# A change to a kernel

A Trainium2 kernel in raw Bass. Each change is traced through the code before it is run; then its result is given, and at the end why.

## The inputs

From the reference program:

~~~python
kernel_name = 'mk_adaln_d1_jaxref_r8_9651f8'
~~~

The reference program's inputs, by name, type and shape:

~~~text
L0_attn_x: float32 [16, 256, 128]
L0_attn_Wq: float32 [128, 128]
L0_attn_bq: float32 [128]
L0_attn_Wk: float32 [128, 128]
L0_attn_bk: float32 [128]
L0_attn_Wv: float32 [128, 128]
L0_attn_bv: float32 [128]
L0_attn_Wo: float32 [128, 128]
L0_attn_bo: float32 [128]
L0_attn_W1: float32 [128, 512]
L0_attn_b1: float32 [512]
L0_attn_W2: float32 [512, 128]
L0_attn_b2: float32 [128]
L0_attn_g1: float32 [128]
L0_attn_beta1: float32 [128]
L0_attn_g2: float32 [128]
L0_attn_beta2: float32 [128]
L0_ffn_W_r: float32 [128, 128]
L0_ffn_W_k: float32 [128, 128]
L0_ffn_W_v: float32 [128, 128]
L0_ffn_mu_r: float32 [128]
L0_ffn_mu_k: float32 [128]
L0_c: float32 [16, 128]
L0_wmod: float32 [128, 768]
~~~

## The kernel

This version passes the check below. Parts that the changes do not touch are left out, as marked.

~~~python
from contextlib import ExitStack
import numpy as np
import concourse.bass as bass
from concourse import mybir
F32 = mybir.dt.float32
BF16 = mybir.dt.bfloat16
ALU = mybir.AluOpType
ACT = mybir.ActivationFunctionType
S, L, D = 16, 256, 128
NC = L // 128
H, DH = 16, 8
# ... lines 12 to 21 stand in the diff
            return ctx.enter_context(nc.sbuf_tensor(name, shape, dt))
# ... lines 23 to 34 stand in the diff
        power = sb("power", [128, 3 * NC])
# ... lines 36 to 62 stand in the diff
        gm_rows = [sb(f"gm_rows{p}", [128, 3, D]) for p in range(2)]
        n1 = [sb(f"n1_{p}", [128, NC, D]) for p in range(2)]
        hT = [sb(f"hT{p}", [128, L]) for p in range(2)]
        exp_k = sb("exp_k", [128, NC, D])
        k_sb = sb("k_sb", [128, NC, D])
        exp_q = sb("exp_q", [128, L])
        qT = sb("qT", [128, L])
        a_sb = sb("a_sb", [128, D + 1])
        wv_mod = sb("wv_mod", [128, D])
# ... lines 72 to 77 left out
        attT = sb("attT", [128, L])
# ... lines 79 to 81 left out
        z1 = sb("z1", [128, NC, D])
        xb = sb("xb", [128, NC, D])
        x2 = [sb(f"x2_{p}", [128, NC, D]) for p in range(2)]
        n3 = sb("n3", [128, NC, D])
        keepT = sb("keepT", [128, 2, L])
        mixT = sb("mixT", [128, 2, L])
        tanh_r = sb("tanh_r", [128, NC, D])
        relu_k = sb("relu_k", [128, L])
        ksqT = sb("ksqT", [128, L])
        wv_gate = sb("wv_gate", [128, D])
        prod = sb("prod", [128, NC, D])
        out_sb = sb("out_sb", [128, NC, D])
        NORMS = ("n1", "ny", "z", "n3")
        chunks = {"n1": S * NC, "ny": NC, "z": NC, "n3": NC}
        stats = {n: sb(f"stats_{n}", [128, chunks[n], 6]) for n in NORMS}
# ... lines 97 to 112 stand in the diff
        (hT_ok, x1T_ok, expk_ok, expq_ok, attT_ok, hida_ok, hidb_ok, keep_ok, a_ok, tanh_ok, reluk_ok, ksq_ok) = map(
            sem, ("hT_ok x1T_ok expk_ok expq_ok attT_ok hida_ok hidb_ok keep_ok a_ok tanh_ok reluk_ok "
                 "ksq_ok").split())
        (n1_ok, ny_ok, n3_ok, k_ok, q_ok, wvm_ok, kvr_ok, den_ok, rden_ok, att_ok, z1_ok, x2_ok, mix_ok,
         prod_ok) = map(sem, ("n1_ok ny_ok n3_ok k_ok q_ok wvm_ok kvr_ok den_ok rden_ok att_ok z1_ok x2_ok mix_ok "
                              "prod_ok").split())
        stats_ok = {n: sem(f"stats_ok_{n}") for n in NORMS}
        mv_ok = {n: sem(f"mv_ok_{n}") for n in NORMS}
        s16_ok, kv_ok, xb_ok, wvg_ok, out_ok = map(sem, "s16_ok kv_ok xb_ok wvg_ok out_ok".split())
        vare_ok = {n: sem(f"vare_ok_{n}") for n in NORMS}
        rstd_ok = {n: sem(f"rstd_ok_{n}") for n in NORMS}
        x_dram = a["x"].rearrange("s (c p) d -> p (s c) d", p=128)
# ... lines 125 to 135 left out
        batches = [(0, 1), (1, 4), (4, 7), (7, 10), (10, 13), (13, 16)]
        def live(j, off):
            return not isinstance(j, int) or 0 <= off < S
        def need(eng, signal, count, most=S):
            if isinstance(count, int):
                count = min(count, most)
                if count <= 0:
                    return
            eng.wait_ge(signal, count)
        block = ctx.enter_context(nc.Block())
# ... lines 146 to 179 stand in the diff
                s = 2 * j + off
# ... lines 181 to 215 stand in the diff
                t = 2 * j + off
                sa, sb_, sd, sc = t, t - 1, t - 2, t - 4
                if live(j, off):
                    need(act, y_mm, sa - 1)
                    need(act, hT_mm, sa + 1)
                    nc.scalar.activation(hT[off % 2][:, :], banks[0][:, 0:L], ACT.Identity, scale=mod_col(CA, sa),
                                         bias=mod_col(SA, sa)).then_inc(hT_ok, 1)
                if live(j, off - 2):
                    need(act, x1T_mm, sd + 1)
                    nc.scalar.activation(x1T[:, :], banks[7][:, 0:L], ACT.Identity, scale=g1_col,
                                         bias=beta1_col).then_inc(x1T_ok, 1)
# ... lines 227 to 232 stand in the diff
                                                    scale=mod_col(KEEP + i, sc), bias=mod_col(SB, sc))
                    last.then_inc(keep_ok, 1)
                if live(j, off):
                    need(act, k_mm, sa + 1)
                    nc.scalar.activation(exp_k[:, :, :], chunked(banks[4]), ACT.Exp, bias=neg1[:, :]).then_inc(expk_ok, 1)
                    need(act, q_mm, sa + 1)
                    nc.scalar.activation(exp_q[:, :], banks[5][:, 0:L], ACT.Exp, bias=neg1[:, :]).then_inc(expq_ok, 1)
                if live(j, off - 2):
                    need(act, w1a_mm, sd + 1)
# ... lines 242 to 244 left out
                if live(j, off - 1):
                    need(act, attT_mm, sb_ + 1)
                    nc.scalar.activation(attT[:, :], banks[0][:, 0:L], ACT.Copy).then_inc(attT_ok, 1)
# ... lines 248 to 252 left out
                if live(j, off):
                    need(act, aks_mm, sa + 1)
                    nc.scalar.activation(a_sb[:, :], banks[3][:, 0:D + 1], ACT.Copy).then_inc(a_ok, 1)
                if live(j, off - 4):
                    need(act, kk_mm, sc + 1)
                    nc.scalar.activation(relu_k[:, :], banks[2][:, 0:L], ACT.Relu).then_inc(reluk_ok, 1)
# ... lines 259 to 262 left out
                    nc.scalar.activation(tanh_r[:, :, :], chunked(banks[4]), ACT.Tanh, scale=0.5).then_inc(tanh_ok, 1)
            steps(act, step)
        @block.gpsimd
        def _(pool):
            nc.gpsimd.memset(ident[:, :], 0.0).then_inc(const_pool, 1)
            nc.gpsimd.memset(headmask[:, :, :], 1.0).then_inc(const_pool, 1)
            pool.wait_ge(const_pool, 2)
            nc.gpsimd.affine_select(out=ident[:, :], in_=ident[:, :], compare_op=ALU.not_equal, fill=1.0, base=0,
                                    pattern=[[-1, 128]], channel_multiplier=1).then_inc(const_pool, 1)
            nc.gpsimd.affine_select(out=headmask[:, :, :], in_=headmask[:, :, :], compare_op=ALU.is_ge, fill=0.0,
                                    base=0, pattern=[[-DH, H], [0, DH]], channel_multiplier=1).then_inc(const_pool, 1)
# ... lines 274 to 280 stand in the diff
                need(pool, mv_ok[name], count)
                nc.gpsimd.tensor_tensor(vare[name][:, first:last], mv[name][:, first:last, 1], eps[:, 0:n],
                                        ALU.add).then_inc(vare_ok[name], 1)
                need(pool, vare_ok[name], count)
                nc.gpsimd.tensor_tensor(rstd[name][:, first:last], vare[name][:, first:last], power[:, 0:n],
                                        ALU.pow).then_inc(rstd_ok[name], 1)
            def batch_scale(i):
                norm_scale("n1", i + 1, NC * batches[i][0], NC * batches[i][1])
            batch_scale(0)
            batch_scale(1)
            def step(j, off):
                t = 2 * j + off
# ... lines 293 to 299 stand in the diff
                if live(j, off):
# ... lines 301 to 308 stand in the diff
                    need(pool, kvr_ok, sa + 1)
                    nc.gpsimd.tensor_tensor(kvs[:, 0:D], kv_raw[:, :], headmask[:, :, :].rearrange("p h d -> p (h d)"),
                                            ALU.mult).then_inc(kv_ok, 1)
                if live(j, off - 2):
# ... lines 313 to 319 stand in the diff
                    need(pool, stored, 16 * sc, 16 * S)
# ... lines 321 to 327 stand in the diff
            nc.vector.memset(ones[:, :], 1.0).then_inc(const_dve, 1)
            nc.vector.memset(neg1[:, :], -1.0).then_inc(const_dve, 1)
            nc.vector.memset(ones3[:, :], 1.0).then_inc(const_dve, 1)
            nc.vector.memset(eps[:, :], EPS_LN).then_inc(const_dve, 1)
            nc.vector.memset(power[:, :], -0.5).then_inc(const_dve, 1)
            def norm_stats(name, source, first=0, last=NC):
                for c in range(first, last):
                    ins = nc.vector.bn_stats(stats[name][:, c, :], source(c))
# ... lines 336 to 346 left out
            def batch_stats(i):
                first, last = NC * batches[i][0], NC * batches[i][1]
                norm_stats("n1", lambda c: x_all[:, c, :], first, last)
                dve.wait_ge(stats_ok["n1"], i + 1)
                norm_mv("n1", first, last)
            def normalise_x(j, off):
                for c in range(NC):
                    at = bass.ds(NC * (2 * j + off) + c, 1)
                    last = nc.vector.tensor_scalar(n1[off % 2][:, c, :], x_all[:, at, :].squeeze(1),
                                                   mv["n1"][:, at, 0], rstd["n1"][:, at], ALU.subtract, ALU.mult)
# ... lines 357 to 426 stand in the diff
                u = banks[1][:, 0:NC * (D + H)].rearrange("p (c e) -> p c e", c=NC)
                y = chunked(banks[1])
                z = chunked(banks[6])
                x2_p = x2[(off - 3) % 2]
# ... lines 431 to 469 stand in the diff
                    nc.vector.scalar_tensor_tensor(qT[:, :], exp_q[:, :], 1.0, banks[5][:, 0:L], ALU.min,
# ... lines 471 to 493 stand in the diff
                if live(j, off - 3):
                    need(dve, h2T_mm, sp_)
                    normalise("n3", n3, lambda c: x2_p[:, c, :], sp_ + 1, n3_ok)
                if live(j, off):
                    need(dve, a_ok, sa + 1)
                    need(dve, bv_in[off % 2], 16 * (j + off // 2 + 1), 16 * S)
                    need(dve, kv_mm, sa + 1)
                    nc.vector.scalar_tensor_tensor(kv_raw[:, :], bv_row[off % 2][:, :], ksum, banks[3][:, 0:D],
                                                   ALU.mult, ALU.add).then_inc(kvr_ok, 1)
                if live(j, off - 1):
                    normalise("ny", ny, lambda c: y[:, c, :], sb_ + 1, ny_ok)
                if live(j, off - 2):
                    need(dve, z_mm, sd + 1)
                    norm_stats("z", lambda c: z[:, c, :])
                    need(dve, stats_ok["z"], sd + 1)
                if live(j, off - 4):
                    need(dve, tanh_ok, sc + 1)
                    need(dve, out_ok, sc)
                    need(dve, v_mm, sc + 1)
                    nc.vector.scalar_tensor_tensor(prod[:, :, :], tanh_r[:, :, :], 1.0, chunked(banks[5]), ALU.add,
# ... lines 514 to 550 stand in the diff
                last.then_inc(signal, 1)
            def bias_into(bank, i):
                nc.tensor.matmul(chunked(bank), ones3[:, 0:128], bias_parts[:, i:i + 1, :].broadcast_to([3, NC, D]),
# ... lines 554 to 560 stand in the diff
                        last = nc.tensor.matmul(banks[6][:, c * D:(c + 1) * D], hid[:, f, c * 128:(c + 1) * 128], w2[:, f, :],
                                                start=False, stop=(f == FF - 1 and c == NC - 1))
                return last
            def step(j, off):
                t = 2 * j + off
                sa, sb_, sd, sc = t, t - 1, t - 2, t - 4
                if live(j, off):
# ... lines 568 to 573 stand in the diff
                    transpose_in(banks[7], ny, x1T_mm)
                if live(j, off - 4):
                    need(pe, n3_ok, sc + 1)
                    need(pe, reluk_ok, sc)
                    transpose_in(banks[2], n3, h2T_mm)
                if live(j, off - 1):
                    need(pe, s16_ok, sb_ + 1)
                    need(pe, kv_ok, sb_ + 1)
                    need(pe, q_ok, sb_ + 1)
                    need(pe, ny_ok, sb_)
# ... lines 584 to 587 left out
                if live(j, off):
                    need(pe, hT_ok, sa + 1)
                    need(pe, k_ok, sa)
                    need(pe, tanh_ok, sa - 4)
# ... lines 592 to 604 stand in the diff
                                                start=True, stop=True)
                    last.then_inc(w1a_mm, 1)
                    need(pe, z1_ok, sd)
                    for f in range(2):
                        last = nc.tensor.matmul(banks[6][:, f * L:(f + 1) * L], w1[:, (2 + f) * 128:(3 + f) * 128],
# ... lines 610 to 615 left out
                if live(j, off):
                    need(pe, k_ok, sa + 1)
                    need(pe, kvr_ok, sa)
                    for c in range(NC):
                        nc.tensor.matmul(banks[3][:, 0:D], n1[off % 2][:, c, :], k_sb[:, c, :], start=(c == 0),
                                         stop=(c == NC - 1))
                    for c in range(NC):
                        last = nc.tensor.matmul(banks[3][:, D:D + 1], k_sb[:, c, :], ones[:, :], start=(c == 0),
# ... lines 624 to 637 stand in the diff
                    for c in range(NC):
                        last = nc.tensor.matmul(banks[4][:, c * D:(c + 1) * D], mixT[:, 0, c * 128:(c + 1) * 128], wrT,
                                                start=True, stop=True)
                    last.then_inc(r_mm, 1)
                if live(j, off - 2):
                    need(pe, hidb_ok, sd + 1)
# ... lines 644 to 646 left out
                if live(j, off):
                    need(pe, a_ok, sa + 1)
                    need(pe, wvm_ok, sa + 1)
                    nc.tensor.matmul(banks[3][:, 0:D], a_sb[:, 0:D], wv_mod[:, :], start=True, stop=True).then_inc(kv_mm, 1)
                if live(j, off - 2):
                    feed_forward_out(0, 2)
                if live(j, off - 4):
                    need(pe, ksq_ok, sc + 1)
                    need(pe, wvg_ok, sc + 1)
                    need(pe, q_ok, sc + 5)
                    for c in range(NC):
                        last = nc.tensor.matmul(banks[5][:, c * D:(c + 1) * D], ksqT[:, c * 128:(c + 1) * 128], wv_gate[:, :],
                                                start=True, stop=True)
                    last.then_inc(v_mm, 1)
# ... lines 661 to 682 stand in the diff
~~~

## The check

Each version is built for the chip and then run in the instruction-level simulator with its race detector on. The run must end, and the outputs must be finite and agree with the reference within bounds. A version can fail by a data race, a semaphore race, a deadlock, NaN or inf, wrong values, a read of memory that it has not written, or a refusal by the build. The simulator fills memory that was never written with NaN and refuses most reads of bytes that still belong to an earlier tile. The race detector takes semaphore waits and drains, with what follows from them, as order. Queue order serves between TensorE's matmuls and transposes, except in the row-tile case below; on another engine it does not order a compute instruction's write after an earlier compute instruction's read, whatever the distance. It also counts as data races, when nothing orders them, two engines on one PSUM bank and 32-partition quadrant, reads included; two matmuls from different row tiles of one tiling mode into one bank and quadrant; and two Pool instructions in which different Q7 cores both read or both write the same 16 partitions, the cores being counted from each operand's start partition. A wait on an engine's compute instruction covers its earlier compute instructions. Most reads of SBUF or PSUM bytes last written under another tensor's name are refused, padding included.

## Change 1, to the kernel above

~~~diff
--- before.py
+++ after.py
@@ -12,10 +12,10 @@
 FF = 4
 EPS_ATTN = 1e-6
 EPS_LN = 1e-5
+WARM = 16
 STEPS_DEEP = 4
 CA, CB, SA, SB, MOVE, KEEP, FIRST, KINDS = 0, 1, 2, 3, 4, 6, 8, 10
-BV_ROW, G_ROW, GB_ROW, GATE_ROW = range(4)
-ROWS = ("bq", "g1", "beta1", "b1", "mu_r", "mu_k")
+G_ROW, GB_ROW, GATE_ROW = range(3)
 def build(nc, a, out, scratch):
     with ExitStack() as ctx:
         def sb(name, shape, dt=F32):
@@ -23,12 +23,14 @@
         def sem(name):
             return ctx.enter_context(nc.semaphore(name))
         banks = [ctx.enter_context(nc.psum_tensor(f"bank{i}", [128, 512], F32)) for i in range(8)]
-        wq, wk, wv, wo = (sb(n, [128, D]) for n in ("wq", "wk", "wv", "wo"))
-        w1 = sb("w1", [128, FF * 128])
-        w2 = sb("w2", [128, FF, D])
+        kqvo = sb("kqvo", [128, 4, D])
+        wk, wq, wv, wo = (kqvo[:, i, :] for i in range(4))
+        w12 = sb("w12", [128, 2, FF * 128])
+        w1, w2 = w12[:, 0, :], w12[:, 1, :].rearrange("p (f d) -> p f d", f=FF)
+        mix_w = sb("mix_w", [128, 3, D])
+        wrT, wkT, wvT = (mix_w[:, i, :] for i in range(3))
+        cols = sb("cols", [128, S + 8])
         wmod = sb("wmod", [128, 6 * D])
-        mix_w = sb("mix_w", [128, 3, D])
-        mix_wT = sb("mix_wT", [128, 3 * D])
         ident = sb("ident", [128, 128])
         ones = sb("ones", [128, 1])
         headmask = sb("headmask", [128, H, DH])
@@ -36,27 +38,21 @@
         eps = sb("eps", [128, 3 * NC])
         ones3 = sb("ones3", [3, L], BF16)
         neg1 = sb("neg1", [128, 1])
-        c_in = sb("c_in", [S, D])
         tanh_c = sb("tanh_c", [128, S])
         silu2 = sb("silu2", [128, S])
         siluT = sb("siluT", [128, S])
         modT = sb("modT", [128, KINDS, S])
-        vec_rows = sb("vec_rows", [8, 128])
-        vec_cols = sb("vec_cols", [128, 8])
         row_in = sb("row_in", [S, 3, D])
         gate_sign = sb("gate_sign", [S, 2, D])
         gate_pos = sb("gate_pos", [S, 2, D])
         gate_size = sb("gate_size", [S, 2, D])
         gates = sb("gates", [S, 2, D])
-        mod_rows = sb("mod_rows", [S, 4, D])
+        mod_rows = sb("mod_rows", [S, 3, D])
+        bv_rows = sb("bv_rows", [S, D])
         bias3 = sb("bias3", [3, 4, D])
-        part_hi = sb("part_hi", [3, 4, D], BF16)
-        part_mid = sb("part_mid", [3, 4, D], BF16)
-        part_lo = sb("part_lo", [3, 4, D], BF16)
-        rest1 = sb("rest1", [3, 4, D])
-        rest2 = sb("rest2", [3, 4, D])
-        pick1 = sb("pick1", [3, 4, D])
-        pick2 = sb("pick2", [3, 4, D])
+        part_mask = sb("part_mask", [3, 2])
+        high = [sb(f"high{i}", [3, 4, D], BF16) for i in range(2)]
+        rest = sb("rest", [3, 4, D])
         bias_parts = sb("bias_parts", [3, 4, D], BF16)
         x_all = sb("x_all", [128, S * NC, D])
         bv_row = [sb(f"bv_row{p}", [128, D]) for p in range(2)]
@@ -97,16 +93,18 @@
         mv = {n: sb(f"mv_{n}", [128, chunks[n], 2]) for n in NORMS}
         vare = {n: sb(f"vare_{n}", [128, chunks[n]]) for n in NORMS}
         rstd = {n: sb(f"rstd_{n}", [128, chunks[n]]) for n in NORMS}
-        x_in = [sem(f"x_in{i}") for i in range(4)]
-        c_loaded, wmod_loaded, vec_loaded, kq_loaded = map(sem, ("c_loaded", "wmod_loaded", "vec_loaded", "kq_loaded"))
-        wvo_loaded, w1_loaded, w2_loaded, mix_loaded = map(sem, ("wvo_loaded", "w1_loaded", "w2_loaded", "mix_loaded"))
-        row_loaded, bias_loaded, rows_stored = map(sem, ("row_loaded", "bias_loaded", "rows_stored"))
+        x_in = [sem(f"x_in{i}") for i in range(3)]
+        cols_loaded, wmod_loaded, kq_loaded = map(sem, ("cols_loaded", "wmod_loaded", "kq_loaded"))
+        wvo_loaded, w12_loaded, mix_loaded = map(sem, ("wvo_loaded", "w12_loaded", "mix_loaded"))
+        row_loaded, bias_loaded, bv_stored, rows_stored = map(sem, ("row_loaded", "bias_loaded", "bv_stored", "rows_stored"))
         bv_in = [sem(f"bv_in{p}") for p in range(2)]
         gm_in = [sem(f"gm_in{p}") for p in range(2)]
         stored = sem("stored")
         const_pool, const_dve = sem("const_pool"), sem("const_dve")
-        pe_setup, act_setup, dve_setup = sem("pe_setup"), sem("act_setup"), sem("dve_setup")
-        parts, shift_cols = sem("parts"), sem("shift_cols")
+        tanh_c_ok, silu_ok = sem("tanh_c_ok"), sem("silu_ok")
+        cols_mm, gates_mm, bv_mm = sem("cols_mm"), sem("gates_mm"), sem("bv_mm")
+        parts, cols_ok, bv_ok = sem("parts"), sem("cols_ok"), sem("bv_ok")
+        gate_ok, shift_cols = sem("gate_ok"), sem("shift_cols")
         (hT_mm, u_mm, x1T_mm, v_mm, k_mm, q_mm, attT_mm, w1a_mm, w1b_mm, h2T_mm, y_mm, aks_mm, z_mm, r_mm,
          kk_mm, kv_mm) = map(sem, ("hT_mm u_mm x1T_mm v_mm k_mm q_mm attT_mm w1a_mm w1b_mm h2T_mm y_mm aks_mm "
                                    "z_mm r_mm kk_mm kv_mm").split())
@@ -146,34 +144,27 @@
         @block.sync
         def _(sp):
             sp.dma_start(x_all[:, 0:NC, :], x_dram[:, 0:NC, :]).then_inc(x_in[0], 16)
-            sp.dma_start(wmod[:, :], a["wmod"]).then_inc(wmod_loaded, 16)
-            sp.dma_start(wk[:, :], a["Wk"]).then_inc(kq_loaded, 16)
-            sp.dma_start(wq[:, :], a["Wq"]).then_inc(kq_loaded, 16)
-            sp.dma_start(x_all[:, NC:2 * NC, :], x_dram[:, NC:2 * NC, :]).then_inc(x_in[1], 16)
-            sp.dma_start(wv[:, :], a["Wv"]).then_inc(wvo_loaded, 16)
-            sp.dma_start(wo[:, :], a["Wo"]).then_inc(wvo_loaded, 16)
-            sp.dma_start(x_all[:, 2 * NC:4 * NC, :], x_dram[:, 2 * NC:4 * NC, :]).then_inc(x_in[2], 16)
-            sp.dma_start(w1[:, :], a["W1"]).then_inc(w1_loaded, 16)
-            sp.dma_start(w2[:, :, :], a["W2"].rearrange("(f p) d -> p f d", p=128)).then_inc(w2_loaded, 16)
-            for i, name in enumerate(("W_r", "W_k", "W_v")):
-                sp.dma_start(mix_w[:, i, :], a[name]).then_inc(mix_loaded, 16)
-            sp.dma_start(x_all[:, 4 * NC:, :], x_dram[:, 4 * NC:, :]).then_inc(x_in[3], 16)
-            sp.wait_ge(dve_setup, 8)
-            sp.dma_start(scratch, mod_rows[:, :, :]).then_inc(rows_stored, 16)
-            sp.wait_ge(rows_stored, 16)
+            sp.dma_start(kqvo[:, 0:2, :], a["kqvo"][:, 0:2, :]).then_inc(kq_loaded, 16)
+            sp.dma_start(kqvo[:, 2:4, :], a["kqvo"][:, 2:4, :]).then_inc(wvo_loaded, 16)
+            sp.dma_start(x_all[:, NC:4 * NC, :], x_dram[:, NC:4 * NC, :]).then_inc(x_in[1], 16)
+            sp.dma_start(w12[:, :, :], a["w12"]).then_inc(w12_loaded, 16)
+            sp.dma_start(x_all[:, 4 * NC:, :], x_dram[:, 4 * NC:, :]).then_inc(x_in[2], 16)
+            sp.wait_ge(bv_ok, 1)
+            sp.dma_start(scratch["bv"], bv_rows[:, :]).then_inc(bv_stored, 16)
+            sp.wait_ge(bv_stored, 16)
             def load_bv(j, off):
                 if not live(j, off):
                     return
                 s, p = 2 * j + off, off % 2
                 need(sp, kvr_ok, s - 1)
-                sp.dma_start(bv_row[p][:, :], scratch[bass.ds(s, 1), BV_ROW, :].broadcast_to([128, D])).then_inc(bv_in[p], 16)
+                sp.dma_start(bv_row[p][:, :], scratch["bv"][bass.ds(s, 1), :].broadcast_to([128, D])).then_inc(bv_in[p], 16)
             def load_gm(j, off):
                 if not live(j, off):
                     return
                 s, p = 2 * j + off, off % 2
                 need(sp, wvg_ok, s - 1)
                 sp.dma_start(gm_rows[p][:, :, :],
-                             scratch[bass.ds(s, 1), G_ROW:, :].broadcast_to([128, 3, D])).then_inc(gm_in[p], 16)
+                             scratch["rows"][bass.ds(s, 1), :, :].broadcast_to([128, 3, D])).then_inc(gm_in[p], 16)
             def store(j, off):
                 if not live(j, off):
                     return
@@ -181,35 +172,28 @@
                 need(sp, out_ok, s + 1)
                 sp.dma_start(out_dram[bass.ds(s, 1), :, :, :].squeeze(0), out_sb[:, :, :]).then_inc(stored, 16)
             load_bv(0, 0)
+            load_bv(0, 1)
+            sp.wait_ge(gate_ok, 4)
+            sp.dma_start(scratch["rows"], mod_rows[:, :, :]).then_inc(rows_stored, 16)
+            sp.wait_ge(rows_stored, 16)
             def step(j, off):
-                load_bv(j, off + 1)
+                if not isinstance(j, int) or off > 0:
+                    load_bv(j, off + 1)
                 load_gm(j, off - 2)
                 store(j, off - 4)
             steps(sp, step)
             sp.wait_ge(stored, 16 * S)
         @block.scalar
         def _(act):
-            act.dma_start(c_in[:, :], a["c"]).then_inc(c_loaded, 16)
-            for i, name in enumerate(("g1", "beta1", "mu_r", "mu_k")):
-                act.dma_start(vec_rows[i:i + 1, :], a[name].rearrange("(a d) -> a d", a=1)).then_inc(vec_loaded, 16)
-            act.dma_start(vec_rows[4:8, :], a["b1"].rearrange("(a d) -> a d", d=128)).then_inc(vec_loaded, 16)
-            for i, name in enumerate(("bk", "bq", "bo", "b2")):
-                act.dma_start(bias3[:, i, :], a[name].rearrange("(a d) -> a d", a=1).broadcast_to([3, D])).then_inc(bias_loaded, 16)
-            for i, name in enumerate(("g2", "beta2", "bv")):
-                act.dma_start(row_in[:, i, :], a[name].rearrange("(a d) -> a d", a=1).broadcast_to([S, D])).then_inc(row_loaded, 16)
-            act.wait_ge(pe_setup, 1)
-            nc.scalar.activation(tanh_c[:, :], banks[0][:, 0:S], ACT.Tanh, scale=0.5).then_inc(act_setup, 1)
-            act.wait_ge(pe_setup, 2)
-            nc.scalar.activation(vec_cols[:, :], banks[5][:, 0:8], ACT.Copy).then_inc(act_setup, 1)
-            act.wait_ge(pe_setup, 6)
-            nc.scalar.activation(mix_wT[:, :], banks[7][:, 0:3 * D], ACT.Copy).then_inc(act_setup, 1)
-            act.wait_ge(act_setup, 2)
+            act.dma_start(cols[:, :], a["cols"]).then_inc(cols_loaded, 16)
+            act.dma_start(wmod[:, :], a["wmod"]).then_inc(wmod_loaded, 16)
+            act.wait_ge(cols_loaded, 16)
+            nc.scalar.activation(tanh_c[:, :], cols[:, 0:S], ACT.Tanh, scale=0.5).then_inc(tanh_c_ok, 1)
+            act.dma_start(mix_w[:, :, :], a["mix_w"]).then_inc(mix_loaded, 16)
             def col(i):
-                return vec_cols[:, i:i + 1]
+                return cols[:, S + i:S + i + 1]
             g1_col, beta1_col = col(0), col(1)
-            act.wait_ge(dve_setup, 3)
-            act.wait_ge(shift_cols, 2)
-            act.wait_ge(wvo_loaded, 32)
+            act.wait_ge(cols_ok, 1)
             def mod_col(kind, s):
                 return modT[:, kind, bass.ds(s, 1)]
             def step(j, off):
@@ -227,6 +211,8 @@
                 if live(j, off - 4):
                     need(act, mix_ok, sc)
                     need(act, h2T_mm, sc + 1)
+                    if isinstance(j, int) and sc == 0:
+                        act.wait_ge(shift_cols, 2)
                     nc.scalar.activation(keepT[:, :, 0:1], modT[:, FIRST:FIRST + 2, bass.ds(sc, 1)], ACT.Copy)
                     for i in range(2):
                         last = nc.scalar.activation(keepT[:, i, 1:L], banks[2][:, 0:L - 1], ACT.Identity,
@@ -274,7 +260,8 @@
             pool.wait_ge(const_pool, 4)
             nc.gpsimd.affine_select(out=headmask[:, :, :], in_=headmask[:, :, :], compare_op=ALU.is_ge, fill=0.0,
                                     base=DH - 1, pattern=[[DH, H], [0, DH]], channel_multiplier=-1).then_inc(const_pool, 1)
-            pool.wait_ge(const_pool, 5)
+            pool.dma_start(bias3[:, :, :], a["bias"].rearrange("(a k) d -> a k d", a=1).broadcast_to([3, 4, D])).then_inc(bias_loaded, 16)
+            pool.dma_start(row_in[:, :, :], a["rows"].rearrange("(a k) d -> a k d", a=1).broadcast_to([S, 3, D])).then_inc(row_loaded, 16)
             pool.wait_ge(const_dve, 5)
             def norm_scale(name, count, first=0, last=NC):
                 n = last - first
@@ -293,7 +280,9 @@
                 sa, sb_, sd, sp_, sc = t, t - 1, t - 2, t - 3, t - 4
                 if live(j, off - 4):
                     need(pool, v_mm, sc)
-                    nc.gpsimd.tensor_tensor(wv_gate[:, :], mix_wT[:, 2 * D:3 * D], gm_rows[off % 2][:, GATE_ROW - 1, :],
+                    if isinstance(j, int) and sc == 0:
+                        pool.wait_ge(mix_loaded, 16)
+                    nc.gpsimd.tensor_tensor(wv_gate[:, :], wvT, gm_rows[off % 2][:, GATE_ROW, :],
                                             ALU.mult).then_inc(wvg_ok, 1)
                 if live(j, off - 3):
                     norm_scale("n3", sp_ + 1)
@@ -301,8 +290,8 @@
                     need(pool, a_ok, sa + 1)
                     nc.gpsimd.tensor_tensor(kvs[:, D:D + H], headmask[:, :, 0], ksum.broadcast_to([128, H]),
                                             ALU.mult).then_inc(s16_ok, 1)
-                if isinstance(j, int) and t < 4:
-                    batch_scale(2 + t)
+                if isinstance(j, int) and 1 <= t <= 4:
+                    batch_scale(1 + t)
                 if live(j, off - 1):
                     norm_scale("ny", sb_ + 1)
                 if live(j, off):
@@ -313,7 +302,7 @@
                     need(pool, x2_ok, sd)
                     need(pool, gm_in[off % 2], 16 * (j + (off - 2) // 2 + 1), 16 * S)
                     nc.gpsimd.tensor_tensor(xb[:, :, :], x_all[:, bass.ds(NC * sd, NC), :],
-                                            gm_rows[off % 2][:, GB_ROW - 1:GB_ROW, :].broadcast_to([128, NC, D]),
+                                            gm_rows[off % 2][:, GB_ROW:GB_ROW + 1, :].broadcast_to([128, NC, D]),
                                             ALU.add).then_inc(xb_ok, 1)
                     norm_scale("z", sd + 1)
                 if live(j, off - 4):
@@ -321,7 +310,6 @@
                     need(pool, prod_ok, sc + 1)
                     nc.gpsimd.tensor_tensor(out_sb[:, :, :], x2[off % 2][:, :, :], prod[:, :, :],
                                             ALU.add).then_inc(out_ok, 1)
-            pool.wait_ge(act_setup, 3)
             steps(pool, step)
         @block.vector
         def _(dve):
@@ -357,70 +345,62 @@
                 last.then_inc(n1_ok, 1)
             dve.wait_ge(x_in[0], 16)
             batch_stats(0)
-            dve.wait_ge(act_setup, 1)
-            nc.vector.scalar_tensor_tensor(silu2[:, :], tanh_c[:, :], 1.0, banks[0][:, 0:S], ALU.add, ALU.mult).then_inc(dve_setup, 1)
+            dve.wait_ge(tanh_c_ok, 1)
+            nc.vector.scalar_tensor_tensor(silu2[:, :], tanh_c[:, :], 1.0, cols[:, 0:S], ALU.add, ALU.mult).then_inc(silu_ok, 1)
+            dve.wait_ge(silu_ok, 1)
+            nc.vector.tensor_scalar(siluT[:, :], silu2[:, :], 0.5, None, ALU.mult).then_inc(silu_ok, 1)
+            dve.wait_ge(const_pool, 3)
+            nc.vector.tensor_scalar(part_mask[:, 0:1], ident[0:3, 0:1], 1.0, None, ALU.subtract)
+            nc.vector.tensor_scalar(part_mask[:, 1:2], ident[0:3, 2:3], -1.0, None, ALU.mult).then_inc(parts, 1)
+            dve.wait_ge(bias_loaded, 16)
+            nc.vector.tensor_scalar(bias3[:, 0:2, :], bias3[:, 0:2, :], 1.0, None, ALU.add).then_inc(parts, 1)
+            def split_rows(first, last, done):
+                rows = slice(first, last)
+                source = bias3
+                for i in range(2):
+                    dve.wait_ge(parts, done + 2 * i)
+                    nc.vector.tensor_copy(high[i][:, rows, :], source[:, rows, :]).then_inc(parts, 1)
+                    dve.wait_ge(parts, done + 2 * i + 1)
+                    dest = bias_parts if i else rest
+                    nc.vector.scalar_tensor_tensor(dest[:, rows, :], high[i][:, rows, :], part_mask[:, i:i + 1],
+                                                   source[:, rows, :], ALU.mult, ALU.add).then_inc(parts, 1)
+                    source = rest
+            split_rows(0, 2, 2)
             dve.wait_ge(rstd_ok["n1"], 1)
             normalise_x(0, 0)
-            dve.wait_ge(dve_setup, 1)
-            nc.vector.tensor_scalar(siluT[:, :], silu2[:, :], 0.5, None, ALU.mult).then_inc(dve_setup, 1)
-            dve.wait_ge(bias_loaded, 64)
-            dve.wait_ge(const_pool, 5)
-            nc.vector.tensor_scalar(bias3[:, 0:2, :], bias3[:, 0:2, :], 1.0, None, ALU.add).then_inc(parts, 1)
-            dve.wait_ge(parts, 1)
-            nc.vector.tensor_copy(part_hi[:, :, :], bias3[:, :, :]).then_inc(parts, 1)
-            dve.wait_ge(parts, 2)
-            nc.vector.tensor_tensor(rest1[:, :, :], bias3[:, :, :], part_hi[:, :, :], ALU.subtract).then_inc(parts, 1)
-            dve.wait_ge(parts, 3)
-            nc.vector.tensor_copy(part_mid[:, :, :], rest1[:, :, :]).then_inc(parts, 1)
-            dve.wait_ge(parts, 4)
-            nc.vector.tensor_tensor(rest2[:, :, :], rest1[:, :, :], part_mid[:, :, :], ALU.subtract).then_inc(parts, 1)
-            dve.wait_ge(parts, 5)
-            nc.vector.tensor_copy(part_lo[:, :, :], rest2[:, :, :]).then_inc(parts, 1)
-            nc.vector.tensor_scalar(pick1[:, :, :], part_hi[:, :, :], ident[0:3, 0:1], None, ALU.mult).then_inc(parts, 1)
-            dve.wait_ge(parts, 7)
-            nc.vector.scalar_tensor_tensor(pick2[:, :, :], part_mid[:, :, :], ident[0:3, 1:2], pick1[:, :, :], ALU.mult,
-                                           ALU.add).then_inc(parts, 1)
-            dve.wait_ge(parts, 8)
-            nc.vector.scalar_tensor_tensor(bias_parts[:, :, :], part_lo[:, :, :], ident[0:3, 2:3], pick2[:, :, :], ALU.mult,
-                                           ALU.add).then_inc(parts, 1)
-            dve.wait_ge(pe_setup, 3)
+            dve.wait_ge(cols_mm, 1)
             raw_cols = banks[1][:, 0:4 * S].rearrange("p (k s) -> p k s", k=4)
             nc.vector.tensor_scalar(modT[:, CA:CB + 1, :], raw_cols[:, CA:CB + 1, :], 1.0, None, ALU.add)
-            nc.vector.tensor_copy(modT[:, SA:SB + 1, :], raw_cols[:, SA:SB + 1, :]).then_inc(dve_setup, 1)
+            nc.vector.tensor_copy(modT[:, SA:SB + 1, :], raw_cols[:, SA:SB + 1, :]).then_inc(cols_ok, 1)
+            dve.wait_ge(x_in[1], 16)
+            batch_stats(1)
+            dve.wait_ge(row_loaded, 16)
+            dve.wait_ge(bv_mm, 1)
+            nc.vector.tensor_tensor(bv_rows[:, :], banks[3][0:S, 0:D], row_in[:, 2, :], ALU.add).then_inc(bv_ok, 1)
             def gate_rows():
-                dve.wait_ge(pe_setup, 4)
-                dve.wait_ge(row_loaded, 48)
+                dve.wait_ge(gates_mm, 1)
                 raw = banks[2][0:S, 0:2 * D].rearrange("p (k d) -> p k d", k=2)
                 nc.vector.tensor_scalar(gate_sign[:, :, :], raw, 0.0, 2.0, ALU.is_ge, ALU.mult)
-                nc.vector.tensor_scalar(gate_pos[:, :, :], raw, 0.25, None, ALU.max).then_inc(dve_setup, 1)
-                dve.wait_ge(dve_setup, 4)
+                nc.vector.tensor_scalar(gate_pos[:, :, :], raw, 0.25, None, ALU.max).then_inc(gate_ok, 1)
+                dve.wait_ge(gate_ok, 1)
                 nc.vector.scalar_tensor_tensor(gate_size[:, :, :], raw, -1.0, gate_pos[:, :, :], ALU.mult,
-                                               ALU.max).then_inc(dve_setup, 1)
-                dve.wait_ge(dve_setup, 5)
+                                               ALU.max).then_inc(gate_ok, 1)
+                dve.wait_ge(gate_ok, 2)
                 nc.vector.scalar_tensor_tensor(gates[:, :, :], gate_sign[:, :, :], -1.0, gate_size[:, :, :], ALU.add,
-                                               ALU.mult).then_inc(dve_setup, 1)
-                dve.wait_ge(dve_setup, 6)
+                                               ALU.mult).then_inc(gate_ok, 1)
+                dve.wait_ge(gate_ok, 3)
                 nc.vector.tensor_tensor(mod_rows[:, G_ROW, :], gates[:, 0, :], row_in[:, 0, :], ALU.mult)
                 nc.vector.tensor_tensor(mod_rows[:, GB_ROW, :], gates[:, 0, :], row_in[:, 1, :], ALU.mult)
-                nc.vector.tensor_scalar(mod_rows[:, GATE_ROW, :], gates[:, 1, :], 0.5, None, ALU.mult).then_inc(dve_setup, 1)
-                dve.wait_ge(pe_setup, 5)
-                nc.vector.tensor_tensor(mod_rows[:, BV_ROW, :], banks[3][0:S, 0:D], row_in[:, 2, :], ALU.add).then_inc(dve_setup, 1)
+                nc.vector.tensor_scalar(mod_rows[:, GATE_ROW, :], gates[:, 1, :], 0.5, None, ALU.mult).then_inc(gate_ok, 1)
             def shift_columns():
-                dve.wait_ge(act_setup, 2)
-                dve.wait_ge(dve_setup, 3)
                 for i in range(2):
-                    mu = vec_cols[:, 2 + i:3 + i]
+                    mu = cols[:, S + 2 + i:S + 3 + i]
                     nc.vector.tensor_scalar(modT[:, FIRST + i, :], modT[:, SB, :], mu, None, ALU.mult)
                     last = nc.vector.tensor_scalar(modT[:, MOVE + i, :], modT[:, CB, :], mu, None, ALU.mult)
                 last.then_inc(shift_cols, 1)
                 dve.wait_ge(shift_cols, 1)
                 nc.vector.tensor_tensor(modT[:, KEEP:KEEP + 2, :], modT[:, CB:CB + 1, :].broadcast_to([128, 2, S]),
                                         modT[:, MOVE:MOVE + 2, :], ALU.subtract).then_inc(shift_cols, 1)
-            gate_rows()
-            shift_columns()
-            dve.wait_ge(x_in[1], 16)
-            dve.wait_ge(x_in[2], 16)
-            batch_stats(1)
             def step(j, off):
                 t = 2 * j + off
                 sa, sb_, sd, sp_, sc = t, t - 1, t - 2, t - 3, t - 4
@@ -431,39 +411,47 @@
                 if live(j, off + 1):
                     need(dve, aks_mm, sa)
                     if isinstance(j, int) and t < 5:
-                        dve.wait_ge(rstd_ok["n1"], (2, 2, 2, 3, 6)[t])
+                        dve.wait_ge(rstd_ok["n1"], (2, 2, 2, 3, 3)[t])
                     normalise_x(j, off + 1)
                 if live(j, off - 1):
                     need(dve, u_mm, sb_ + 1)
                     nc.vector.tensor_scalar(den[:, :, :], u[:, :, D:D + H], EPS_ATTN, None, ALU.add).then_inc(den_ok, 1)
                     need(dve, den_ok, sb_ + 1)
                     nc.vector.reciprocal(rden[:, :, :], den[:, :, :]).then_inc(rden_ok, 1)
+                if live(j, off - 3):
+                    need(dve, rstd_ok["z"], sp_ + 1)
+                    for c in range(NC):
+                        last = nc.vector.scalar_tensor_tensor(z1[:, c, :], z[:, c, :], mv["z"][:, c, 0:1],
+                                                              gm_rows[(off - 3) % 2][:, G_ROW, :], ALU.subtract, ALU.mult)
+                    last.then_inc(z1_ok, 1)
+                if live(j, off - 1):
                     need(dve, rden_ok, sb_ + 1)
                     for c in range(NC):
                         last = nc.vector.tensor_tensor(att[:, c, :].rearrange("p (h d) -> p h d", h=H),
                                                        u[:, c, 0:D].rearrange("p (h d) -> p h d", h=H),
                                                        rden[:, c, :].unsqueeze(2).broadcast_to([128, H, DH]), ALU.mult)
                     last.then_inc(att_ok, 1)
-                if live(j, off - 3):
-                    need(dve, rstd_ok["z"], sp_ + 1)
-                    for c in range(NC):
-                        last = nc.vector.scalar_tensor_tensor(z1[:, c, :], z[:, c, :], mv["z"][:, c, 0:1],
-                                                              gm_rows[(off - 3) % 2][:, G_ROW - 1, :], ALU.subtract, ALU.mult)
-                    last.then_inc(z1_ok, 1)
-                    need(dve, xb_ok, sp_ + 1)
-                    need(dve, out_ok, sp_ - 1)
-                    need(dve, z1_ok, sp_ + 1)
-                    for c in range(NC):
-                        last = nc.vector.scalar_tensor_tensor(x2_p[:, c, :], z1[:, c, :], rstd["z"][:, c:c + 1],
-                                                              xb[:, c, :], ALU.mult, ALU.add)
-                    last.then_inc(x2_ok, 1)
                 if live(j, off):
                     need(dve, expk_ok, sa + 1)
                     nc.vector.scalar_tensor_tensor(k_sb[:, :, :], exp_k[:, :, :], 1.0, chunked(banks[4]), ALU.min,
                                                    ALU.max).then_inc(k_ok, 1)
                 if live(j, off - 3):
+                    need(dve, xb_ok, sp_ + 1)
+                    need(dve, out_ok, sp_ - 1)
+                    need(dve, z1_ok, sp_ + 1)
+                    for c in range(NC):
+                        last = nc.vector.scalar_tensor_tensor(x2_p[:, c, :], z1[:, c, :], rstd["z"][:, c:c + 1],
+                                                              xb[:, c, :], ALU.mult, ALU.add)
+                    last.then_inc(x2_ok, 1)
                     need(dve, x2_ok, sp_ + 1)
                     norm_stats("n3", lambda c: x2_p[:, c, :])
+                if live(j, off - 4):
+                    need(dve, keep_ok, sc + 1)
+                    for i in range(2):
+                        last = nc.vector.scalar_tensor_tensor(mixT[:, i, :], banks[2][:, 0:L], modT[:, MOVE + i, bass.ds(sc, 1)],
+                                                              keepT[:, i, :], ALU.mult, ALU.add)
+                    last.then_inc(mix_ok, 1)
+                if live(j, off - 3):
                     need(dve, stats_ok["n3"], sp_ + 1)
                 if live(j, off):
                     need(dve, expq_ok, sa + 1)
@@ -471,23 +459,17 @@
                                                    ALU.max).then_inc(q_ok, 1)
                 if live(j, off - 3):
                     norm_mv("n3")
-                if live(j, off - 4):
-                    need(dve, keep_ok, sc + 1)
-                    for i in range(2):
-                        last = nc.vector.scalar_tensor_tensor(mixT[:, i, :], banks[2][:, 0:L], modT[:, MOVE + i, bass.ds(sc, 1)],
-                                                              keepT[:, i, :], ALU.mult, ALU.add)
-                    last.then_inc(mix_ok, 1)
-                if isinstance(j, int) and t < 4:
-                    if t == 0:
-                        dve.wait_ge(x_in[3], 16)
-                    batch_stats(2 + t)
+                if isinstance(j, int) and 1 <= t <= 4:
+                    if t == 1:
+                        dve.wait_ge(x_in[2], 16)
+                    batch_stats(1 + t)
                 if live(j, off - 1):
                     need(dve, y_mm, sb_ + 1)
                     norm_stats("ny", lambda c: y[:, c, :])
                     need(dve, stats_ok["ny"], sb_ + 1)
                 if live(j, off):
                     need(dve, kv_mm, sa)
-                    nc.vector.tensor_scalar(wv_mod[:, :], wv[:, :], modT[:, CA, bass.ds(sa, 1)], None,
+                    nc.vector.tensor_scalar(wv_mod[:, :], wv, modT[:, CA, bass.ds(sa, 1)], None,
                                             ALU.mult).then_inc(wvm_ok, 1)
                 if live(j, off - 1):
                     norm_mv("ny")
@@ -514,37 +496,34 @@
                                                    ALU.mult).then_inc(prod_ok, 1)
                 if live(j, off - 2):
                     norm_mv("z")
+                if isinstance(j, int):
+                    if t == 0:
+                        split_rows(2, 4, 6)
+                        gate_rows()
+                    elif t == 1:
+                        shift_columns()
+                    elif t == STEPS_DEEP:
+                        dve.wait_ge(rstd_ok["n1"], len(batches))
             steps(dve, step)
         @block.tensor
         def _(pe):
-            pe.wait_ge(const_pool, 5)
-            pe.wait_ge(c_loaded, 16)
-            nc.tensor.transpose(banks[0][:, 0:S], c_in[:, :], ident[0:S, 0:S]).then_inc(pe_setup, 1)
-            pe.wait_ge(vec_loaded, 80)
-            nc.tensor.transpose(banks[5][:, 0:8], vec_rows[:, :], ident[0:8, 0:8]).then_inc(pe_setup, 1)
-            pe.wait_ge(dve_setup, 2)
+            pe.wait_ge(const_pool, 3)
+            for _ in range(WARM):
+                nc.tensor.matmul(banks[6][:, 0:128], ident[:, :], ident[:, :], start=True, stop=True)
+            pe.wait_ge(silu_ok, 2)
             pe.wait_ge(wmod_loaded, 16)
             for i, chunk in enumerate((1, 4, 0, 3)):
                 last = nc.tensor.matmul(banks[1][:, i * S:(i + 1) * S], wmod[:, chunk * D:(chunk + 1) * D], siluT[:, :],
                                         start=True, stop=True)
-            last.then_inc(pe_setup, 1)
+            last.then_inc(cols_mm, 1)
             for i, chunk in enumerate((2, 5)):
                 last = nc.tensor.matmul(banks[2][0:S, i * D:(i + 1) * D], siluT[:, :], wmod[:, chunk * D:(chunk + 1) * D],
                                         start=True, stop=True)
-            last.then_inc(pe_setup, 1)
-            pe.wait_ge(dve_setup, 3)
-            pe.wait_ge(wvo_loaded, 32)
-            nc.tensor.matmul(banks[3][0:S, 0:D], modT[:, SA, :], wv[:, :], start=True, stop=True).then_inc(pe_setup, 1)
-            pe.wait_ge(mix_loaded, 48)
-            for i in range(3):
-                last = nc.tensor.transpose(banks[7][:, i * D:(i + 1) * D], mix_w[:, i, :], ident[:, :])
-            last.then_inc(pe_setup, 1)
-            pe.wait_ge(kq_loaded, 32)
-            pe.wait_ge(w1_loaded, 16)
-            pe.wait_ge(w2_loaded, 16)
-            pe.wait_ge(parts, 9)
-            pe.wait_ge(act_setup, 3)
-            wrT, wkT = mix_wT[:, 0:D], mix_wT[:, D:2 * D]
+            last.then_inc(gates_mm, 1)
+            def bv_product():
+                pe.wait_ge(cols_ok, 1)
+                pe.wait_ge(wvo_loaded, 16)
+                nc.tensor.matmul(banks[3][0:S, 0:D], modT[:, SA, :], wv, start=True, stop=True).then_inc(bv_mm, 1)
             def transpose_in(bank, tile, signal):
                 for c in range(NC):
                     last = nc.tensor.transpose(bank[:, c * 128:(c + 1) * 128], tile[:, c, :], ident[:, :])
@@ -554,7 +533,7 @@
                                  start=True, stop=False)
             def residual_into(bank, tileT, c):
                 return nc.tensor.matmul(bank[:, c * D:(c + 1) * D], tileT[:, c * 128:(c + 1) * 128], ident[:, :],
-                                        start=False, stop=False, is_transpose=RES_TRANSPOSE)
+                                        start=False, stop=False, is_transpose=True)
             def feed_forward_out(f0, f1):
                 for f in range(f0, f1):
                     for c in range(NC):
@@ -568,6 +547,10 @@
                     need(pe, n1_ok, sa + 1)
                     need(pe, attT_ok, sa - 1)
                     transpose_in(banks[0], n1[off % 2], hT_mm)
+                    if isinstance(j, int) and t == 0:
+                        bv_product()
+                        pe.wait_ge(kq_loaded, 16)
+                        pe.wait_ge(parts, 6)
                 if live(j, off - 2):
                     need(pe, ny_ok, sd + 1)
                     need(pe, hida_ok, sd)
@@ -592,13 +575,15 @@
                     bias_into(banks[4], 0)
                     for c in range(NC):
                         last = nc.tensor.matmul(banks[4][:, c * D:(c + 1) * D], hT[off % 2][:, c * 128:(c + 1) * 128],
-                                                wk[:, :], start=False, stop=(c == NC - 1))
+                                                wk, start=False, stop=(c == NC - 1))
                     last.then_inc(k_mm, 1)
                     need(pe, q_ok, sa)
                     need(pe, prod_ok, sa - 4)
                     nc.tensor.matmul(banks[5][:, 0:L], bias_parts[:, 1, :], ones3[:, :], start=True, stop=False)
-                    nc.tensor.matmul(banks[5][:, 0:L], wq[:, :], hT[off % 2][:, :], start=False, stop=True).then_inc(q_mm, 1)
-                if live(j, off - 2):
+                    nc.tensor.matmul(banks[5][:, 0:L], wq, hT[off % 2][:, :], start=False, stop=True).then_inc(q_mm, 1)
+                if live(j, off - 2):
+                    if isinstance(j, int) and sd == 0:
+                        pe.wait_ge(w12_loaded, 16)
                     need(pe, x1T_ok, sd + 1)
                     for f in range(2):
                         last = nc.tensor.matmul(banks[7][:, f * L:(f + 1) * L], w1[:, f * 128:(f + 1) * 128], x1T[:, :],
@@ -624,14 +609,18 @@
                                                 stop=(c == NC - 1))
                     last.then_inc(aks_mm, 1)
                 if live(j, off - 1):
+                    if isinstance(j, int) and sb_ == 0:
+                        pe.wait_ge(parts, 10)
                     need(pe, attT_ok, sb_ + 1)
                     bias_into(banks[1], 2)
                     for c in range(NC):
                         residual_into(banks[1], hT[(off - 1) % 2], c)
-                        last = nc.tensor.matmul(banks[1][:, c * D:(c + 1) * D], attT[:, c * 128:(c + 1) * 128], wo[:, :],
+                        last = nc.tensor.matmul(banks[1][:, c * D:(c + 1) * D], attT[:, c * 128:(c + 1) * 128], wo,
                                                 start=False, stop=(c == NC - 1))
                     last.then_inc(y_mm, 1)
                 if live(j, off - 4):
+                    if isinstance(j, int) and sc == 0:
+                        pe.wait_ge(mix_loaded, 16)
                     need(pe, mix_ok, sc + 1)
                     nc.tensor.matmul(banks[2][:, 0:L], wkT, mixT[:, 1, :], start=True, stop=True).then_inc(kk_mm, 1)
                     need(pe, k_ok, sc + 5)
@@ -661,22 +650,33 @@
                 if live(j, off - 2):
                     feed_forward_out(2, FF).then_inc(z_mm, 1)
             steps(pe, step)
-RES_TRANSPOSE = True
-_NAMES = ("x", "Wq", "bq", "Wk", "bk", "Wv", "bv", "Wo", "bo", "W1", "b1", "W2", "b2", "g1", "beta1", "g2", "beta2")
-_INS = {f"L0_attn_{n}": n for n in _NAMES}
-_INS |= {f"L0_ffn_{n}": n for n in ("W_r", "W_k", "W_v", "mu_r", "mu_k")}
-_INS |= {"L0_c": "c", "L0_wmod": "wmod"}
 def kernel(**inputs):
     import concourse.bacc as bacc
     from concourse.bass_utils import run_bass_kernel_spmd
     nc = bacc.Bacc("TRN2", target_bir_lowering=False, num_devices=1)
+    attn = {n: inputs[f"L0_attn_{n}"] for n in ("x", "Wq", "bq", "Wk", "bk", "Wv", "bv", "Wo", "bo", "W1", "b1", "W2", "b2",
+                                               "g1", "beta1", "g2", "beta2")}
+    ffn = {n: inputs[f"L0_ffn_{n}"] for n in ("W_r", "W_k", "W_v", "mu_r", "mu_k")}
+    laid_out = {
+        "x": attn["x"],
+        "wmod": inputs["L0_wmod"],
+        "cols": np.concatenate([np.asarray(inputs["L0_c"]).T]
+                               + [np.reshape(v, (-1, 128)).T for v in (attn["g1"], attn["beta1"], ffn["mu_r"],
+                                                                      ffn["mu_k"], attn["b1"])], axis=1),
+        "kqvo": np.stack([attn[n] for n in ("Wk", "Wq", "Wv", "Wo")], axis=1),
+        "w12": np.stack([attn["W1"], np.reshape(attn["W2"], (FF, 128, D)).transpose(1, 0, 2).reshape(128, FF * D)], axis=1),
+        "mix_w": np.stack([np.asarray(ffn[n]).T for n in ("W_r", "W_k", "W_v")], axis=1),
+        "bias": np.stack([attn[n] for n in ("bk", "bq", "bo", "b2")]),
+        "rows": np.stack([attn[n] for n in ("g2", "beta2", "bv")]),
+    }
     arrays, aps = {}, {}
-    for name, short in _INS.items():
-        arr = np.ascontiguousarray(inputs[name])
+    for name, arr in laid_out.items():
+        arr = np.ascontiguousarray(arr)
         arrays[f"in_{name}"] = arr
-        aps[short] = nc.dram_tensor(f"in_{name}", arr.shape, mybir.dt.from_np(arr.dtype), kind="ExternalInput").ap()
+        aps[name] = nc.dram_tensor(f"in_{name}", arr.shape, mybir.dt.from_np(arr.dtype), kind="ExternalInput").ap()
     out = nc.dram_tensor("out", (S, L, D), F32, kind="ExternalOutput").ap()
-    scratch = nc.dram_tensor("mod_rows_dram", (S, 4, D), F32, kind="Internal").ap()
+    scratch = {"bv": nc.dram_tensor("bv_rows_dram", (S, D), F32, kind="Internal").ap(),
+               "rows": nc.dram_tensor("mod_rows_dram", (S, 3, D), F32, kind="Internal").ap()}
     build(nc, aps, out, scratch)
     r = run_bass_kernel_spmd(nc, [arrays], core_ids=[0])
     return r.results[0]["out"]
~~~

### Trace

1. The hunks, in order.
   - Constants: `WARM`, three row indices, `ROWS` dropped.
   - Weights packed in `kqvo`, `w12`, `mix_w`, `cols`. Setup buffers and semaphores are replaced by `bv_rows`, `part_mask`, `high`, `rest`, `cols_ok`, `bv_ok`, `gate_ok` and others.
   - sync: merged loads, two scratch tensors, `load_bv(0, 1)` hoisted.
   - scalar: `tanh_c` from `cols`; later waits on `cols_ok` and `shift_cols`.
   - gpsimd: two DMAs, `const_pool` 5 and `act_setup` waits dropped, batches at t=1..4.
   - vector: new bias split; bv, gate and shift rows moved; z1, att, x2 and mixT reordered.
   - tensor: warm matmuls in bank 6, `bv_product`, first-use load waits.
   - host: transposes and stacking.

2. Layout. `np.stack` of `("Wk", "Wq", "Wv", "Wo")` on axis 1 gives [128,4,128], matching `wk, wq, wv, wo`. `cols` is 16 + 1+1+1+1+4 = 24 = S+8 columns, and `cols[:, S + 2 + i]` is mu_r, then mu_k. W2 becomes [p, f, d], as `w2` views it. `mix_w` holds the transposes that the PE used to make. Every view agrees.

3. Does the new bias split still give three bf16 parts? `part_mask` column 0 is ident−1 = (0,−1,−1); column 1 is (0,0,−1). Partition 0 keeps b in `rest`; partitions 1 and 2 get b−hi. `high[1]` is bf16 of that, and only partition 2 subtracts it. Results are hi, mid, lo in bf16, as before.
   `parts`: mask 1, bias add 2, then copy 3, rest 4, copy 5, bias_parts 6. Each read is preceded by its wait: 2, 3, 4, 5. The second call starts at 6 and ends at 10. PE waits 6 before bias rows 0 and 1, and 10 at t=1 before row 2. The second call writes rows 2:4, disjoint from the rows PE reads at t=0. `ones3` and `ones` are earlier DVE writes, so `parts` 6 covers them.

4. Constants. `const_pool` goes 1, 2, ident 3, headmask 4, 5, so a wait at 3 covers ident for PE and DVE. Is headmask's last write ordered before Pool's read now that the wait at 5 is gone? The Trainium skill warns that consecutive Pool instructions are no barrier between Q7 cores. Here `batch_scale(0)` runs `need(pool, vare_ok[name], count)` on a later Pool instruction, and that covers the earlier select before `kvs` is formed.

5. Startup for progress. DVE stats batch 0, waits `tanh_c_ok`, makes siluT (`silu_ok` 2), splits, waits `rstd_ok` 1 from Pool, writes n1, then waits `cols_mm`. PE reaches `cols_mm` after `silu_ok` 2 and wmod. PE t=0 transposes n1, then `bv_product` waits `cols_ok` 1, which DVE gives before waiting `bv_mm`. DVE's batch 1 needs only `x_in[1]`, now samples 1–3. No cycle appears.

6. PSUM reuse.
   - Bank 1: DVE reads `raw_cols`; PE next writes u at t=1, after `cols_ok`.
   - Bank 3: DVE reads rows 0:16 for `bv_rows`; PE's next write needs `k_ok` 1, a later DVE instruction.
   - Bank 2: gates are read at the end of DVE t=0; the next write shown is h2T at t=4 behind `n3_ok` 1, produced by DVE at t=3.
   - Bank 6: only PE follows the warm matmuls, in queue order, until w1b at t=2.

7. Removed waits. `wv` on DVE in `wv_mod`: `bv_mm` follows PE's `wvo_loaded` wait, and `modT` CA is likewise ordered through `cols_ok` and `bv_mm`. `wo` on PE is covered by the same wait. ACT's `neg1` is an earlier DVE write than `cols_ok`. `cols` on DVE follows `tanh_c_ok`, which follows `cols_loaded`. `w1` and `w2` are behind `w12_loaded` at sd=0, `wkT`/`wrT` behind `mix_loaded` on PE, `wvT` behind the same on Pool. Keep columns are read after ACT's `shift_cols` 2, set by DVE at t=1.

8. Scratch. `bv` is stored after `bv_ok` 1 and loaded after `bv_stored` 16. `load_bv` for 0 and 1 use different buffers and semaphores; sample 2 comes at off=1 behind `kvr_ok` 1, and off=0 is skipped so sample 1 is not loaded twice. `gate_ok` counts 1, 2, 3, 4 with waits between dependents; the rows store waits 4. DVE reaches that at the end of t=0, needing only bv row 0, already issued. gm loads begin at off=2.

9. Batches. DVE t=1..4 handles batches 2..5; Pool the same. Normalise needs sample t+1: t=2 sample 3 batch 1 (count 2), t=3 sample 4 (count 3), t=4 sample 5 (count 3). Sample 7 at t=6 needs batch 3, and DVE waits 6 at the end of t=4. Is t=4 unrolled? The `steps` body is left out. The old tuple's only wait of 6 sat at t=4, and `live` tests `off` alone for an integer j. So t=4 is likely an integer step. Pool's `batch_scale(5)` precedes its remaining t=4 work and waits for DVE stats issued before DVE's wait, so no cycle.

10. DVE reorder.
   - z1 moves ahead of att: it needs `rstd_ok["z"]` from Pool's previous step. Rewriting z1 after last step's x2 read is ordered by the `x2_ok` wait of that step. PE's `z1_ok` wait is met earlier.
   - x2 follows k_sb; its three waits came along, and Pool's xb is from step t−1.
   - mixT now precedes q: `keep_ok` sc+1 implies `h2T_mm` sc+1, which PE issues after the previous step's kk and r, so rewriting mixT is ordered. ACT issues keep before exp_k, so no new cycle. ACT's keep read of bank 2 ends at `keep_ok`; PE overwrites only after `mix_ok`.
   - `norm_mv("n3")` still follows the `stats_ok` wait, and `keep_ok` orders it after the previous n3 normalise. `norm_mv("z")` follows the `z1_ok` wait.
   - att only moves later, its `rden_ok` wait with it.

11. Operand rules. New DVE inputs start at partition 0. The Pool DMAs are fp32 to fp32 with a broadcast source, and no Pool instruction touches PSUM. SBUF use shrinks.

12. No fault was found. The riskiest new access is `bv_product` writing bank 3 inside step 0; it closes with `need(pe, k_ok, sa + 1)` before the next bank 3 write. The hidden `steps` body leaves a small risk. The forecast is a pass.

Verdict before the run: it passes the check (chance of passing: 87 in 100).

### Result

The version passed the check.

## Why change 1 passed

A near version deadlocked:

~~~text
DeadlockException: Deadlock detected!
simulate(): machine quiescent with 33 timeline(s) still parked — deadlock:
  core 0 I-1566: parked on SemWait { wait: SyncWait { sync_type: semaphore, id: 181, ant_name: Some("kv_ok"), wait_mode: sem_ge_imm, wait_value: Some(1), wait_reg: None }, receive_overhead_ns: 12 }
  core 0 I-173: parked on SemWait { wait: SyncWait { sync_type: semaphore, id: 134, ant_name: Some("k_mm"), wait_mode: sem_ge_imm, wait_value: Some(2), wait_reg: None }, receive_overhead_ns: 8 }
[cut]
~~~

From that version to this one:

~~~diff
--- before.py
+++ after.py
@@ -291,6 +291,6 @@
                     nc.gpsimd.tensor_tensor(kvs[:, D:D + H], headmask[:, :, 0], ksum.broadcast_to([128, H]),
                                             ALU.mult).then_inc(s16_ok, 1)
-                if isinstance(j, int) and t < 4:
-                    batch_scale(2 + t)
+                if isinstance(j, int) and 1 <= t <= 4:
+                    batch_scale(1 + t)
                 if live(j, off - 1):
                     norm_scale("ny", sb_ + 1)
@@ -461,4 +461,6 @@
                     norm_mv("n3")
                 if isinstance(j, int) and 1 <= t <= 4:
+                    if t == 1:
+                        dve.wait_ge(x_in[2], 16)
                     batch_stats(1 + t)
                 if live(j, off - 1):
@@ -501,5 +503,4 @@
                     elif t == 1:
                         shift_columns()
-                        dve.wait_ge(x_in[2], 16)
                     elif t == STEPS_DEEP:
                         dve.wait_ge(rstd_ok["n1"], len(batches))
~~~

The riskiest spot is Pool's batch order. `batch_scale(i)` waits for `mv_ok["n1"]`, and it stands before the product that raises `kv_ok` in the same step. DVE now runs batch 2 at t=1, after `need(dve, u_mm, sb_ + 1)`. On PE, u needs `need(pe, kv_ok, sb_ + 1)`.

This version pairs `if isinstance(j, int) and 1 <= t <= 4:` with `batch_scale(1 + t)`. At t=0 Pool therefore raises `kv_ok` to 1 with only batches 0 and 1 in front, whose statistics DVE makes before its first step. At t=1 its batch 2 waits for DVE statistics that need `kv_ok` no higher than 1.

The near version kept `if isinstance(j, int) and t < 4:` and `batch_scale(2 + t)`. Pool at t=0 waited for batch 2, DVE at t=1 waited for `u_mm` 1, PE waited for `kv_ok` 1, and that increment stood behind Pool's wait. The message shows the `kv_ok` wait of 1. ACT's wait for `k_mm` 2 follows from PE standing still. The rule comes from the code: each engine's stream runs in order, so a wait blocks the later increment.

The other lines move `dve.wait_ge(x_in[2], 16)` ahead of `batch_stats(2)`, which reads samples 4 to 6. Its old place was after that read.

On a chip. No chip run of this version is shown, and a pass in the simulator leaves that open.

The trace in hindsight. Step 9 decides the case, but only in part. It says "DVE t=1..4 handles batches 2..5; Pool the same", which is right, and then tests only the t=4 wait for a cycle. The chain at t=0 and t=1 through `kv_ok`, PE's u and `u_mm` is never walked, nor is the `x_in[2]` wait ahead of batch 2. Step 5 tests startup only up to batch 1.

Recounted: `parts` reaches 6, then 10; the `rstd_ok` waits of 2, 3 and 3 at t=2, 3 and 4 match samples 3, 4 and 5.

Step 9 infers from the old tuple that t=4 is an integer step, since the body of `steps` is left out. The pass agrees with that and settles the doubt in step 12.

To carry over. When per-step work of a producer engine is moved to a later step, and the consumer's matching wait stands before an increment that the producer needs to get there, move that wait to a later step too or behind that increment, and walk the first two trips from that wait through every increment queued behind it back to the producer.
